# A change to a kernel

A Trainium2 kernel in raw Bass. Each change is traced through the code before it is run; then its result is given, and at the end why.

## The inputs

The reference program's inputs, by name, type and shape:

~~~text
L0_attn_x: float32 [2, 2048, 128]
L0_attn_time_decay: float32 [128]
L0_attn_time_first: float32 [128]
L0_attn_time_shift: float32 [1, 1, 128]
L0_attn_Wk: float32 [128, 128]
L0_attn_Wv: float32 [128, 128]
L0_attn_Wr: float32 [128, 128]
L0_attn_Wck: float32 [512, 128]
L0_attn_Wcv: float32 [128, 512]
L0_attn_Wcr: float32 [128, 128]
L0_attn_ln1_w: float32 [128]
L0_attn_ln1_b: float32 [128]
L0_attn_ln2_w: float32 [128]
L0_attn_ln2_b: float32 [128]
L0_ffn_w1_w: float32 [512, 128]
L0_ffn_w1_s: float32 [512]
L0_ffn_w2_w: float32 [512, 128]
L0_ffn_w2_s: float32 [512]
L0_ffn_h1_w: float32 [512, 512]
L0_ffn_h1_s: float32 [512]
L0_ffn_h2_w: float32 [512, 512]
L0_ffn_h2_s: float32 [512]
L0_ffn_w3_w: float32 [128, 512]
L0_ffn_w3_s: float32 [128]
L1_attn_W_in: float32 [128, 512]
L1_attn_conv_w: float32 [4, 1, 256]
L1_attn_conv_b: float32 [256]
L1_attn_W_x: float32 [256, 96]
L1_attn_W_dt: float32 [64, 256]
L1_attn_b_dt: float32 [256]
L1_attn_A_log: float32 [256, 16]
L1_attn_D: float32 [256]
L1_attn_W_out: float32 [256, 128]
L1_ffn_gate_w: float32 [128, 8]
L1_ffn_gate_b: float32 [8]
L1_ffn_w1: float32 [8, 128, 512]
L1_ffn_w3: float32 [8, 128, 512]
L1_ffn_w2: float32 [8, 512, 128]
~~~

## The kernel

This version passes the check below. Parts that the changes do not touch are left out, as marked.

~~~python
from contextlib import ExitStack, contextmanager
import concourse.bass as bass
from concourse import mybir
F32 = mybir.dt.float32
BF16 = mybir.dt.bfloat16
F16 = mybir.dt.float16
ALU = mybir.AluOpType
ACT = mybir.ActivationFunctionType
AX = mybir.AxisListType
P = 128
B = 2
T = 2048
# ... lines 13 to 15 left out
FC = FFN // P
# ... lines 17 to 21 left out
E = 8
EPS = 1e-5
WS = 64.0
# ... lines 25 to 44 left out
        def sb(name, shape, dt=F32, scope=ctx):
            return scope.enter_context(nc.sbuf_tensor(name, shape, dt))
# ... lines 47 to 117 left out
def finish(nc, ctx, src, outT):
    done = ctx.enter_context(nc.semaphore("out_done"))
# ... lines 120 to 132 left out
def phase_time_mix(nc, G):
    vec, X, XA, G2, col, ds = G.vec, G.X, G.XA, G.G2, G.col, G.ds
    mem = ExitStack()
    with mem:
        def sb(name, shape, dt=F32):
            return mem.enter_context(nc.sbuf_tensor(name, shape, dt))
# ... lines 139 to 162 left out
        S = mem.enter_context(semaphores_of_phase(nc, "tm_", names))
# ... lines 164 to 167 left out
        def _(sp):
            sp.dma_start(X[:, 0, 0:N], G.xT[:, 0, 0:N]).then_inc(S["x_row0"], 16)
            sp.dma_start(X[:, 1, 0:N], G.xT[:, 1, 0:N]).then_inc(S["x_row1"], 16)
            sp.wait_ge(S["x_row1"], 16)
            sp.dma_start(X[:, :, N:2 * N], G.xT[:, :, N:2 * N]).then_inc(G.x_loaded, 16)
            with sp.Fori(2, NT) as t:
                sp.wait_ge(G.x_loaded, t * 16 - 16)
                sp.dma_start(X[:, :, ds(t)], G.xT[:, :, ds(t)]).then_inc(G.x_loaded, 16)
            for dst, src in ((G.cvw[:, :, :], G.cv_w), (G.ternw[:, :, :], G.tern_w), (G.hidw[:, :, :, :], G.hid_w),
                             (G.w3w[:, :], G.w3_w)):
                sp.dma_start(dst, src).then_inc(G.ffn_loaded, 16)
            for dst, src in ((G.ssmw[:, :], G.ssm_w), (G.dtw[:, :], G.dt_w), (G.sel[:, :, :], G.selectors)):
                sp.dma_start(dst, src).then_inc(G.ssm_loaded, 16)
# ... lines 181 to 275 left out
        def _(act):
# ... lines 277 to 287 left out
            def inverse_roots(t):
                for b in range(B):
# ... lines 290 to 292 left out
                    nc.scalar.activation(lnv[:, b, N:2 * N], bank[:], ACT.Ln, bias=G.eps2_c,
                                         scale=1.0 + EPS).then_inc(S["logs"], 1)
# ... lines 295 to 299 left out
                    nc.scalar.activation(rstd[:, b, :], lnv[:, b, :], ACT.Exp, scale=-0.5).then_inc(S["rstd"], 1)
# ... lines 301 to 304 left out
            def ln2_inverse_root(t):
                for b in range(B):
# ... lines 307 to 312 left out
                    nc.scalar.activation(rstd[:, b, 0:N], lnv[:, b, 0:N], ACT.Exp, scale=-0.5).then_inc(S["rstd2"], 1)
# ... lines 314 to 368 left out
        def _(dve):
# ... lines 370 to 431 left out
            def sums(t):
                for b in range(B):
# ... lines 434 to 436 left out
                    nc.vector.tensor_tensor_scan(run[:, b, 2, 1:N + 1], fac[:, b, 0, :], fac[:, b, 1, :],
                                                 run[:, b, 2, 0:1], ALU.mult, ALU.add).then_inc(S["sums"], 1)
# ... lines 439 to 454 left out
            def numerators(t):
                for b in range(B):
                    dve.wait_ge(S["bv"], at(t, b))
                    nc.vector.tensor_tensor_scan(run[:, b, 3, 1:N + 1], fac[:, b, 0, :], bv[:, b, :],
                                                 run[:, b, 3, 0:1], ALU.mult, ALU.add).then_inc(S["numer"], 1)
            def blend(t):
# ... lines 461 to 469 left out
                for b in range(B):
                    dve.wait_ge(S["blend"], at(t, b))
                    nc.vector.tensor_tensor(o[:, b, :], o[:, b, :], run[:, b, 3, 0:N], ALU.add).then_inc(S["shift"], 1)
# ... lines 473 to 505 left out
def phase_ffn(nc, G):
# ... lines 507 to 510 left out
    with mem:
        def sb(name, shape, dt=F32):
            return mem.enter_context(nc.sbuf_tensor(name, shape, dt))
        scaled = sb("scaled2", [P, B, N])
# ... lines 515 to 544 left out
        Y = [mem.enter_context(nc.psum_tensor(f"pY2_{b}", [P, N], F32)) for b in range(B)]
# ... lines 546 to 557 left out
        S = mem.enter_context(semaphores_of_phase(nc, "ffn_", names))
# ... lines 559 to 563 left out
        GROUPS = 2 * B * FC
# ... lines 565 to 577 left out
        def _(pe):
# ... lines 579 to 635 left out
            def head_after(t, g, first):
                for b, f in KEYS_AFTER.get(g, ()):
                    if (b, f) == (0, 0):
                        pe.wait_ge(S["hidden"], nth(t - 1, B - 1, FC - 1))
# ... lines 640 to 645 left out
                if g in (2, 3):
                    if not first:
                        pe.wait_ge(S["scaledC"], at(t - 2, g - 2))
# ... lines 649 to 667 left out
            def body(t, first, last_):
                pe.wait_ge(S["w_low"], TERN)
                for b in range(B):
                    pe.wait_ge(S["z_low"], at(t, b))
                    for f in range(FC):
                        i = b * FC + f
                        if i >= 2:
                            pe.wait_ge(S["hidden"], t * (B * FC) + (i - 1))
# ... lines 676 to 682 left out
                        last.then_inc(S["up"], 1)
# ... lines 684 to 687 left out
                for g in range(GROUPS):
                    layer, b, o = group(g)
                    hi, lo, ready, up = ((A_hi, A_lo, S["hidden_low"], S["up1"]), (B_hi, B_lo, S["gelu1_low"], S["up2"]))[layer]
# ... lines 691 to 694 left out
                    elif BANK[g] < 3:
                        pe.wait_ge(S["hidden"], nth(t, B - 1, FC - 2 + BANK[g] // 2))
# ... lines 697 to 704 left out
                    last.then_inc(up, 1)
                    if not last_:
                        head_after(t + 1, g, first)
                for b in range(B):
                    if not last_:
                        pe.wait_ge(S["normedB"], at(t + 1, b))
                    elif not first:
                        pe.wait_ge(S["scaledC"], at(t - 1, b))
# ... lines 713 to 716 left out
                    last.then_inc(S["down"], 1)
# ... lines 718 to 724 left out
            for c in range(CB):
                pe.wait_ge(S["diag"], c + 1)
                nc.tensor.matmul(R[1 + c][:], G.ones, stage[:, c, :], start=True, stop=True).then_inc(S["spread"], 1)
# ... lines 728 to 743 left out
        def _(act):
            def square(b, src, done, ready, count, scale=1.0):
                act.wait_ge(ready, count)
                nc.scalar.activation(sq[:, b, :], src[:], ACT.Square, scale=scale).then_inc(done, 1)
            def inverse_root(b, src, variance, log, done, count):
# ... lines 749 to 751 left out
                nc.scalar.activation(rstd[:, b, :], lnv[:, b, :], ACT.Exp, scale=-0.5).then_inc(done, 1)
            def weights_high(i):
                w, hi, _ = weights[i]
                nc.scalar.activation(hi, w, ACT.Copy, scale=WS).then_inc(S["w_high"], 1)
            def key_relu(t, b, f, bank):
# ... lines 757 to 760 left out
                nc.scalar.activation(relu[:, i % 2, :], bank[:], ACT.Relu, scale=KS / (WS * WS)).then_inc(S["relus"], 1)
            def gate(t, b):
                act.wait_ge(S["gate_in"], at(t, b))
                nc.scalar.activation(rc[:, b, :], M[b][:], ACT.Tanh, scale=0.5 / WS).then_inc(S["gate"], 1)
# ... lines 765 to 776 left out
            def head():
# ... lines 778 to 780 left out
                nc.scalar.activation(w3_hi[:, :], Y[0][:], ACT.Copy, scale=WS).then_inc(S["w3_high"], 1)
# ... lines 782 to 826 left out
            def body(t, first, last_):
# ... lines 828 to 830 left out
                for b in range(B):
                    for f in range(FC):
                        i = b * FC + f
                        act.wait_ge(S["up"], nth(t, b, f))
                        if i >= 2:
                            act.wait_ge(S["hidden"], t * (B * FC) + (i - 1))
                        nc.scalar.activation(silu[:, i % 2, :], R[2 * (i % 2)][:], ACT.Silu,
                                             scale=col("w1_s", f)).then_inc(S["silus"], 1)
# ... lines 839 to 843 left out
                for g in range(GROUPS):
                    layer, b, o = group(g)
                    scales, up, done, low_before, low = (
                        ("h1_s", S["up1"], S["gelu1"], S["hidden_low"], S["gelu1_low"]),
                        ("h2_s", S["up2"], S["gelu2"], S["gelu1_low"], S["gelu2_low"]))[layer]
                    act.wait_ge(up, nth(t, b, o))
                    act.wait_ge(low if b else low_before, nth(t, b - 1 if b else B - 1, o))
                    nc.scalar.activation(stage[:, o, :], R[BANK[g]][:], ACT.Gelu, scale=col(scales, o)).then_inc(done, 1)
# ... lines 852 to 866 left out
            nc.scalar.activation(mix[:, 0, :], mix[:, 0, :], ACT.Exp, scale=-0.5).then_inc(G.ssm["rstd"], 1)
# ... lines 868 to 911 left out
        def _(dve):
# ... lines 913 to 917 left out
            def scale(b, src, ready, done, count, dst, factor=1.0):
# ... lines 919 to 921 left out
            def add_residual(t, b, scaled_, added):
                dve.wait_ge(scaled_, at(t, b))
                nc.vector.tensor_tensor(X[:, b, ds(t)], X[:, b, ds(t)], scaled[:, b, :], ALU.add).then_inc(added, 1)
            def mixing(t, rows_):
                if not isinstance(t, int) or t:
                    dve.wait_ge(S["keys"], nth(t - 1, B - 1, FC - 1))
                for b in rows_:
                    nc.vector.tensor_scalar(tsg[:, b, :], G2[:, b, ds(t)], col("time_shift"), col("ln2_b"),
                                            ALU.mult, ALU.add).then_inc(S["tsg"], 1)
                for b in rows_:
                    dve.wait_ge(S["tsg"], at(t, b))
                    nc.vector.scalar_tensor_tensor(out=mix[:, b, :], in0=G2[:, b, ds(t, 1)], scalar=G.one_m_ts,
                                                   in1=tsg[:, b, :], op0=ALU.mult, op1=ALU.add).then_inc(S["mixed"], 1)
# ... lines 935 to 952 left out
            def gated(t, b):
                dve.wait_ge(S["values"], at(t, b))
                dve.wait_ge(S["gate"], at(t, b))
                nc.vector.scalar_tensor_tensor(out=rc[:, b, :], in0=rc[:, b, :], scalar=1.0, in1=Y[b][:],
                                               op0=ALU.add, op1=ALU.mult).then_inc(S["gated"], 1)
            def residual(t, b):
                dve.wait_ge(S["gated"], at(t, b))
                nc.vector.scalar_tensor_tensor(out=z[:, b, :], in0=rc[:, b, :], scalar=0.5 / (WS * KS),
                                               in1=XA[:, b, ds(t)], op0=ALU.mult, op1=ALU.add).then_inc(S["residual"], 1)
# ... lines 962 to 1030 left out
            def body(t, first, last_):
                if not first and not last_:
                    mixing(t + 1, range(B))
                for i in range(B * FC + 1):
                    if i < B * FC:
                        b, f = i // FC, i % FC
                        dve.wait_ge(S["silus"], nth(t, b, f))
# ... lines 1038 to 1041 left out
                        nc.vector.scalar_tensor_tensor(out=stage[:, f, :], in0=R[2 * (i % 2) + 1][:],
                                                       scalar=col("w2_s", f), in1=silu[:, i % 2, :],
                                                       op0=ALU.mult, op1=ALU.mult).then_inc(S["hidden"], 1)
                    if i:
                        b, f = (i - 1) // FC, (i - 1) % FC
                        dve.wait_ge(S["hidden"], nth(t, b, f))
# ... lines 1048 to 1083 left out
            for c in range(CB):
                dve.wait_ge(S["spread"], c + 1)
# ... lines 1086 to 1117 left out
def phase_ssm(nc, G):
# ... lines 1119 to 1123 left out
    with mem:
        def sb(name, shape, dt=F32):
            return mem.enter_context(nc.sbuf_tensor(name, shape, dt))
# ... lines 1127 to 1134 left out
        scaled = sb("scaled3", [P, B, N])
# ... lines 1136 to 1151 left out
        S = G.ssm
# ... lines 1153 to 1176 left out
        def _(sp):
            sp.dma_start(G.gatew[:, :], G.gate_w).then_inc(G.gate_loaded, 16)
            w2 = G.moe_w2.rearrange("p (e u) m -> p e (u m)", e=E // 2)
            for i in range(PIECES):
                if i >= 2:
                    sp.wait_ge(S["w_low"], i - 1)
# ... lines 1183 to 1185 left out
        def _(pe):
            def prep(t, b, step):
                if step == 0:
                    wait_past(pe, S["relu"], chunk(t, b, 0) - 1)
                    wait_past(pe, S["scaledC"], at(t, b) - 3)
# ... lines 1191 to 1224 left out
            def next_stage(n):
                i, step = divmod(n, 2)
                if step == 0:
                    pe.wait_ge(S["addedC"], i + 1)
                    if i == 0:
                        pe.wait_ge(S["relu"], NT * B * CB)
                        pe.wait_ge(S["scaledC"], NT * B - 2)
# ... lines 1232 to 1242 left out
            def tail(t, b, step):
                if is_final(t):
                    pe.wait_ge((S["next_parked"], S["next_logs"])[step], EARLY)
                if step == 0:
# ... lines 1247 to 1251 left out
                    last.then_inc(S["down"], 1)
# ... lines 1253 to 1306 left out
        def _(act):
            def inverse_root(variance, log, done, t, b):
# ... lines 1309 to 1311 left out
                nc.scalar.activation(rstd[:, b, :], lnv[:, b, :], ACT.Exp, scale=-0.5).then_inc(done, 1)
            def prep(t, b, step):
# ... lines 1314 to 1349 left out
                elif step == 8:
                    act.wait_ge(S["magnitude"], chunk(t, b, CB - 1))
                    nc.scalar.activation(dtu[:, b, :, :], dtu[:, b, :, :], ACT.Exp, scale=-1.0).then_inc(S["expm"], 1)
# ... lines 1353 to 1355 left out
            def next_stage(n):
                i, step = divmod(n, 2)
                if step == 0:
                    act.wait_ge(S["next_centred"], i + 1)
                    if i == 0:
                        act.wait_ge(S["split3"], NT * B)
                        act.wait_ge(S["scaledC"], NT * B - 2)
# ... lines 1363 to 1367 left out
                else:
# ... lines 1369 to 1371 left out
                    nc.scalar.activation(sq[:, i % 2, :], sq[:, i % 2, :], ACT.Exp, scale=-0.5).then_inc(S["next_rstd"], 1)
            def tail(t, b, step):
                if step == 0:
# ... lines 1375 to 1377 left out
                    act.wait_ge(S["down"], at(t, b))
# ... lines 1379 to 1381 left out
            def decay(t, b, n):
                wait_past(act, S["scan"], slot_before(t, b, n))
                for c in range(CB):
                    last = nc.scalar.activation(dA[:, slot(b, n), c, :], dt[:, b, c, :], ACT.Exp,
                                                scale=negA[:, c, n:n + 1])
# ... lines 1387 to 1405 left out
            def split_weights(t, b, k):
                act.wait_ge(S[f"w_in{k}"], at(t, b) * 16)
                nc.scalar.activation(G.moe_hi[:, piece(t, b, k), :].rearrange("p a m -> p (a m)"), raw[:, k, :], ACT.Copy,
                                     scale=WS).then_inc(S["w_high"], 1)
                nc.scalar.activation(raw[:, k, :], raw[:, k, :], ACT.Copy, scale=WS).then_inc(S["w_scaled"], 1)
# ... lines 1411 to 1429 left out
        def _(pool):
# ... lines 1431 to 1447 left out
            def tail(t, b, step):
                if step == 0:
                    pool.wait_ge(S["y"], chunk(t, b, CB - 1))
                    wait_past(pool, S["down"], at(t, b) - 1)
                    nc.gpsimd.tensor_tensor(ygate[:, :, :], h[b][:, :, :], sgate[b][:, :, :], ALU.mult)\
                      .then_inc(S["ygated"], 1)
                elif step == 1:
                    pool.wait_ge(S["scaledC"], at(t, b))
# ... lines 1456 to 1461 left out
            def keep(t, b, n):
                nc.gpsimd.tensor_copy(carry[:, b, n, :], hs[:, slot(b, n), :, N - 1]).then_inc(S["kept"], 1)
# ... lines 1464 to 1489 left out
        def _(dve):
# ... lines 1491 to 1497 left out
            def tail(t, b, step):
                if step == 0:
                    dve.wait_ge(S["acc"], state(t, b, DST - 1))
                    for c in range(CB):
                        nc.vector.scalar_tensor_tensor(out=h[b][:, c, :], in0=h[b][:, c, :], scalar=col("D", c),
                                                       in1=YB[c][:], op0=ALU.mult, op1=ALU.add).then_inc(S["y"], 1)
                elif step == 1:
                    dve.wait_ge(S["rstdC"], at(t, b))
                    wait_past(dve, S["addedC"], at(t, b) - B)
                    nc.vector.tensor_tensor(scaled[:, b, :], Q[0][:], rstd[:, b, :], ALU.mult)\
                      .then_inc(S["scaledC"], 1)
            def scan(t, b, n):
# ... lines 1510 to 1512 left out
                wait_past(dve, S["kept"], slot_before(t, b, n))
# ... lines 1514 to 1543 left out
            nc.vector.tensor_reduce(wsum[:, :], G.wout, AX.X, ALU.add).then_inc(S["wsum"], 1)
# ... lines 1545 to 1557 left out
            for c in range(CB):
                dve.wait_ge(S["magnitude"], c + 1)
                nc.vector.tensor_scalar(dt[:, 0, c, :], YB[c][:], col("b_dt", c), 0.0, ALU.add, ALU.max)\
# ... lines 1561 to 1563 left out
            nc.vector.tensor_tensor(dt[:, 0, :, :], dt[:, 0, :, :], dtu[:, 0, :, :], ALU.add).then_inc(S["dt"], 1)
# ... lines 1565 to 1569 left out
def phase_moe(nc, G):
    vec, X, ds = G.vec, G.X, G.ds
    mem = ExitStack()
    TC = N // P
    GROUPS = NT * B
    CHUNKS = GROUPS * TC
    PAIRS = 2 * CHUNKS
    ROWS = 2 * P
    TILES = (PAIRS * P + E * (ROWS - 1)) // ROWS
    COLS = 2 * TILES
    UNITS = 2 * TILES
    PARTS = 8
    PP = PAIRS // PARTS
# ... lines 1583 to 1589 stand in the diff
    with mem:
        def sb(name, shape, dt=F32):
# ... lines 1592 to 1605 stand in the diff
        keep = sb("keep4", [P, E, CHUNKS], F16)
        rev = sb("rev4", [P, E])
        sq = sb("sq4", [P, 2, N])
        lnv = rstd = sq
        xn = G.convw[:, :, :, :].rearrange("p c k m -> p c (k m)")
        xt = sb("xt4", [P, 2, TC, 2 * P], F16)
        logits = sb("logits4", [P, E, CHUNKS])
        best = sb("best4", [P, 2, CHUNKS])
        equal = sb("equal4", [P, E, CHUNKS])
        first = sb("first4", [P, CHUNKS])
        picks = sb("picks4", [P, 2, E, CHUNKS])
        gap = sb("gap4", [P, CHUNKS])
        ratio = sb("ratio4", [P, CHUNKS])
        logs2 = sb("logs2_4", [P, CHUNKS])
        share = sb("share4", [P, CHUNKS])
        squared_share = sb("squared_share4", [P, CHUNKS])
        chosen = sb("chosen4", [P, E, CHUNKS], F16)
        so_far = sb("so_far4", [P, E, CHUNKS], F16)
        grid = sb("grid4", [P, E, GRID])
        tiles_of = sb("tiles_of4", [P, E])
        tiles_to = sb("tiles_to4", [P, E])
        tiles_from = sb("tiles_from4", [P, E])
        one8 = sb("one8_4", [P, E])
        place = sb("place4", [P, E, CHUNKS])
# ... lines 1630 to 1635 stand in the diff
        past = sb("past4", [1, TILES, E])
# ... lines 1637 to 1646 stand in the diff
        xn_hi, xn_lo = (g[:, k * PARTED:(k + 1) * PARTED, :, :].rearrange("p s r d -> p s (r d)") for k in range(2))
        x16 = sb("x16_4", [P, 2, 2, ROWS], F16)
        silu = sb("silu4", [P, 2, 2 * ROWS])
        hid = sb("hid4", [P, HR, 2 * ROWS])
        hid_hi = sb("hid_hi4", [P, HR, 2 * ROWS], F16)
        hid_lo = sb("hid_lo4", [P, HR, 2 * ROWS], F16)
        y = sb("y4", [P, YR, 2, P])
        w13_hi, w13_lo = G.moe_hi[:, 0:E, :], G.moe_lo[:, 0:E, :]
        w2_hi, w2_lo = (w[:, E:, :].rearrange("p u m -> p (u m)").rearrange("p (e m) -> p e m", e=E)
                        for w in (G.moe_hi, G.moe_lo))
        room = sb("room4", [P, PAIRS * (P + 3 * COLS)], F16)
        low_hot = room[:, 0:PAIRS * P].rearrange("p (k l) -> p k l", k=PAIRS)
        hot_soon = room[:, PAIRS * P:PAIRS * (P + 3 * SOON)].rearrange("p (k w c) -> p k w c", k=PAIRS, w=3)
        hot_late = room[:, PAIRS * (P + 3 * SOON):].rearrange("p (k w c) -> p k w c", k=PAIRS, w=3)
        back = room[:, 0:2 * PAIRS * P].bitcast(F32).rearrange("p (k c d) -> p k c d", k=2, c=CHUNKS)
        scaled = sq
        total = hid[:, :, :].rearrange("p r (j d) -> p r j d", j=TC)
        sums = sb("sums4", [P, CHUNKS])
        minus = sb("minus4", [P, CHUNKS])
        var = sb("var4", [P, CHUNKS])
        scale = sb("scale4", [P, CHUNKS])
        R1 = mem.enter_context(nc.psum_tensor("pR1_4", [P, 2, N], F32))
        R3 = mem.enter_context(nc.psum_tensor("pR3_4", [P, 2, N], F32))
        XG = mem.enter_context(nc.psum_tensor("pX4", [P, 2, N], F32))
        Y = mem.enter_context(nc.psum_tensor("pY4", [P, 2, N], F32))
        turns = [w[:, :, :].rearrange("p b n -> p (b n)").rearrange("p (j m) -> p j m", j=TC) for w in (R3, Y)]
        scores = XG[:, 0, 0:CHUNKS * E].rearrange("p (c e) -> p e c", e=E)
        rank = XG[:, 1, 0:E * CHUNKS].rearrange("p (e c) -> p e c", e=E)
        counts = R1[:, 0, 0:E]
        listed_soon, listed_late = Y[:, 0, 0:2 * SOON], Y[:, 1, 0:2 * LATE]
        names = ("lanes lanes_in consts "
# ... lines 1678 to 1685 stand in the diff
        def tile_of(i):
            return i % B, ds(i // B)
        def slab(i):
            return slice(i * TC, (i + 1) * TC)
        def late(i):
            return i - EARLY
        @block.sync
        def _(sp):
            by_part = rows.rearrange("(p c) d -> p c d", c=CHUNKS)
            for i in range(GROUPS):
# ... lines 1696 to 1706 stand in the diff
                sp.dma_start(G.outT[:, b, t], X[:, b, t]).then_inc(S["stored"], 16)
            sp.wait_ge(S["stored"], GROUPS * 16)
        @block.tensor
        def _(pe):
            def product(out, w_hi, w_lo, x_hi, x_lo, start, stop):
                nc.tensor.matmul(out, w_hi, x_hi, start=start, stop=False)
                nc.tensor.matmul(out, w_hi, x_lo, start=False, stop=False)
                return nc.tensor.matmul(out, w_lo, x_hi, start=False, stop=stop)
            def centre(i):
                b, t = tile_of(i)
                nc.tensor.matmul(R1[:, i % 2, :], G.centre, X[:, b, t], start=True, stop=True).then_inc(S["centred"], 1)
# ... lines 1718 to 1723 left out
            def score(i):
                if late(i) >= 0:
                    pe.wait_ge(S["normed"], late(i) + 1)
                for j in range(TC):
                    c = i * TC + j
# ... lines 1729 to 1731 left out
            def turn(i):
# ... lines 1733 to 1736 left out
                for j in range(TC):
# ... lines 1738 to 1752 left out
            pe.wait_ge(S["rows_out"], GROUPS)
# ... lines 1754 to 1762 left out
            for q in range(PARTS):
                pe.wait_ge(S["hot_part"], 1)
                pe.wait_ge(S["hot_pair"], 1)
                pe.wait_ge(S["hot_low"], q + 1)
# ... lines 1767 to 1769 left out
            last.then_inc(S["listed"], 1)
            for q in range(QUARTERS):
                pe.wait_ge(S["hot_part"], q + 2)
                pe.wait_ge(S["hot_pair"], q + 2)
# ... lines 1774 to 1776 left out
            last.then_inc(S["listed"], 1)
            def x_turn(i):
                pe.wait_ge(S[f"gathered{i % GR}"], 32 * (i // GR + 1))
                if i >= 2:
                    pe.wait_ge(S["x_in"], i - 1)
# ... lines 1782 to 1785 left out
                last.then_inc(S["x_turned"], 1)
            def of_expert(w, e, m):
                return w[:, bass.ds(e, 1), m].rearrange("p a m -> p (a m)")
            def up(n, e):
                i, u = divmod(n, 2)
                if u == 0:
                    pe.wait_ge(S["x_in"], i + 1)
                if n >= 2:
                    pe.wait_ge(S["hidden"], n - 1)
# ... lines 1795 to 1799 left out
                last.then_inc(S["up"], 1)
            def down(n, e):
                i, u = divmod(n, 2)
                pe.wait_ge(S["hid_low"], n + 1)
                if u == 0 and i >= 2:
                    pe.wait_ge(S["y_out"], i - 1)
# ... lines 1806 to 1815 left out
                last.then_inc(S["down"], 1)
            def expert_of(i):
                return pe.value_load(expert[0:1, i:i + 1], min_val=0, max_val=E - 1)
            pe.wait_ge(S["expert"], 1)
# ... lines 1820 to 1831 left out
            for i in range(GROUPS):
                pe.wait_ge(S["scaledC"], i + 1)
# ... lines 1834 to 1838 left out
                last.then_inc(S["turnedC"], 1)
        @block.scalar
        def _(act):
# ... lines 1842 to 1844 left out
            def inverse_root(i):
# ... lines 1846 to 1848 left out
                nc.scalar.activation(rstd[:, i % 2, :], lnv[:, i % 2, :], ACT.Exp, scale=-0.5).then_inc(S["rstd"], 1)
# ... lines 1850 to 1855 left out
            def put_rows(i):
# ... lines 1857 to 1859 left out
                most = TC // 2 if i < GROUPS - 2 else TC
# ... lines 1861 to 1867 left out
            for i in range(2, GROUPS):
# ... lines 1869 to 1872 left out
            put_rows(GROUPS - 2)
            put_rows(GROUPS - 1)
# ... lines 1875 to 1879 left out
            nc.scalar.activation(share[:, :], logs2[:, :], ACT.Exp, scale=-1.0).then_inc(S["share"], 1)
            act.wait_ge(S["hot_col"], 1)
            nc.scalar.activation(hot_soon[:, :, 1, :], hot_soon[:, :, 0, :], ACT.Identity, scale=part_f[:, 0:1])\
              .then_inc(S["hot_part"], 1)
            for q in range(QUARTERS):
                k = slice(q * QP, (q + 1) * QP)
                act.wait_ge(S["hot_col"], q + 2)
                nc.scalar.activation(hot_late[:, k, 1, :], hot_late[:, k, 0, :], ACT.Identity, scale=part_f[:, 0:1])\
                  .then_inc(S["hot_part"], 1)
            def hid_high(n):
                act.wait_ge(S["hidden"], n + 1)
                if n >= HR:
                    act.wait_ge(S["down"], n - HR + 1)
                nc.scalar.activation(hid_hi[:, n % HR, :], hid[:, n % HR, :], ACT.Copy).then_inc(S["hid_high"], 1)
# ... lines 1894 to 1900 stand in the diff
                i, u = divmod(n, 2)
                act.wait_ge(S["up"], n + 1)
                if n >= 2:
                    act.wait_ge(S["hidden"], n - 1)
                nc.scalar.activation(silu[:, u, :], R1[:, u, :], ACT.Silu, scale=1.0 / WS).then_inc(S["silus"], 1)
                if n >= 1:
                    hid_high(n - 1)
                if u == 0 and i >= 2:
                    put_y(i - 2)
            hid_high(UNITS - 1)
            act.preload_act_table_set("natural_log_exp_and_others")
            put_y(TILES - 2)
            put_y(TILES - 1)
            def spread(i):
                act.wait_ge(S["minus"], i + 1)
                for j in range(TC):
                    c = i * TC + j
                    last = nc.scalar.activation(xn[:, i % 2, j * P:(j + 1) * P], total[:, i % 4, j, :], ACT.Square,
                                                bias=minus[:, c:c + 1], accum_out=var[:, c:c + 1])
                last.then_inc(S["squaredC"], 1)
            def inverse_spread(i):
                act.wait_ge(S["weighted"], i + 1)
                nc.scalar.activation(var[:, slab(i)], var[:, slab(i)], ACT.Ln, bias=G.eps_c, scale=1.0 / P)\
                  .then_inc(S["logC"], 1)
                act.wait_ge(S["logC"], i + 1)
                nc.scalar.activation(var[:, slab(i)], var[:, slab(i)], ACT.Exp, scale=-0.5).then_inc(S["rstdC"], 1)
            for i in range(GROUPS + 1):
                if i < GROUPS:
                    spread(i)
                if i >= 1:
                    inverse_spread(i - 1)
# ... lines 1932 to 1939 stand in the diff
                    pool.wait_ge(S["turned"], i - PARTED + 1)
                nc.gpsimd.tensor_tensor(xn_lo[:, i % PARTED, :], G.normed[i], xn_hi[:, i % PARTED, :], ALU.subtract)\
                  .then_inc(S["xn_low"], 1)
            def gather(i):
                if i >= GR:
                    pool.wait_ge(S["x_turned"], i - GR + 1)
                for r in range(2):
                    nc.gpsimd.indirect_dma_start(
                        g[:, i % GR, r, :], None, rows,
                        bass.IndirectOffsetOnAxis(ap=source[:, 2 * i + r:2 * i + r + 1], axis=0))\
                      .then_inc(S[f"gathered{i % GR}"], 16)
            for r in range(2):
# ... lines 1952 to 1985 stand in the diff
            nc.vector.tensor_copy(ident16[:, :], G.ident).then_inc(S["lanes_in"], 1)
            dve.wait_ge(S["lanes_in"], 2)
            nc.vector.memset(keep[:, :, 0], 0.0)
            nc.vector.tensor_copy(lane_h[:, :], lane_f[:, :])
            nc.vector.tensor_scalar(rev[:, :], lane_f[:, 0:E], -1.0, float(E), ALU.mult, ALU.add)
            nc.vector.tensor_scalar(later[:, :], lane_f[:, :], part_f[:, 0:1], -1.0, ALU.is_le, ALU.mult)\
              .then_inc(S["consts"], 1)
            dve.wait_ge(S["consts"], 1)
            nc.vector.tensor_scalar(part_f[:, :], part_f[:, :], 1.0, None, ALU.add).then_inc(S["lanes_in"], 1)
            def normalise(i):
# ... lines 1996 to 2000 left out
            def put_rows(i):
# ... lines 2002 to 2004 left out
                nc.vector.tensor_copy(xt[:, i % 2, TC // 2:, :], turns[i % 2][:, TC // 2:, :]).then_inc(S["rows_out2"], 1)
# ... lines 2006 to 2009 left out
            gate_b = vec[:, VECS["gate_b"]:VECS["gate_b"] + E].unsqueeze(2).to_broadcast([P, E, CHUNKS])
            rev_all = rev[:, :].unsqueeze(2).to_broadcast([P, E, CHUNKS])
            def over_experts(v):
                return v.unsqueeze(1).to_broadcast([P, E, CHUNKS])
            def last_expert(v):
                return v.rearrange("p e c -> p c e")
            dve.wait_ge(S["scores"], GROUPS)
            nc.vector.tensor_tensor(logits[:, :, :], scores, gate_b, ALU.add).then_inc(S["logits"], 1)
# ... lines 2018 to 2030 left out
            nc.vector.scalar_tensor_tensor(out=logits[:, :, :], in0=picks[:, 0, :, :], scalar=-BIG, in1=logits[:, :, :],
                                           op0=ALU.mult, op1=ALU.add).then_inc(S["masked"], 1)
# ... lines 2033 to 2059 left out
            nc.vector.tensor_reduce(tiles_of[:, :], grid[:, :, :], AX.X, ALU.add).then_inc(S["tiles_of"], 1)
# ... lines 2061 to 2076 left out
            nc.vector.tensor_reduce(pos[:, :].rearrange("p (k c) -> p k c", k=2),
                                    placed[:, :, :, :].rearrange("p k e c -> p k c e"), AX.X, ALU.add)\
              .then_inc(S["pos"], 1)
            dve.wait_ge(S["pos"], 1)
            nc.vector.tensor_copy(pos_i[:, :], pos[:, :]).then_inc(S["pos_i"], 1)
# ... lines 2082 to 2086 left out
            nc.vector.scalar_tensor_tensor(out=low_h[:, :], in0=col_h[:, :], scalar=-float(P), in1=pos[:, :],
                                           op0=ALU.mult, op1=ALU.add).then_inc(S["low_h"], 1)
            dve.wait_ge(S["low_h"], 1)
            def column(hot, k, first_, count):
                n = k.stop - k.start
                nc.vector.tensor_tensor(hot[:, k, 0, :], lane_h[:, first_:first_ + count].unsqueeze(1).to_broadcast([P, n, count]),
                                        col_h[:, k].unsqueeze(2).to_broadcast([P, n, count]), ALU.is_equal)\
                  .then_inc(S["hot_col"], 1)
            def pair(hot, k, count, made):
                dve.wait_ge(S["hot_col"], made)
                nc.vector.tensor_tensor(hot[:, k, 2, :], hot[:, k, 0, :],
                                        lane_h[:, k].unsqueeze(2).to_broadcast([P, k.stop - k.start, count]), ALU.mult)\
                  .then_inc(S["hot_pair"], 1)
            column(hot_soon, slice(0, PAIRS), 0, SOON)
            for q in range(PARTS):
                k = slice(q * PP, (q + 1) * PP)
                nc.vector.tensor_tensor(low_hot[:, k, :], lane_h[:, :].unsqueeze(1).to_broadcast([P, PP, P]),
                                        low_h[:, k].unsqueeze(2).to_broadcast([P, PP, P]), ALU.is_equal)\
                  .then_inc(S["hot_low"], 1)
                if q == 0:
                    pair(hot_soon, slice(0, PAIRS), SOON, 1)
            column(hot_late, slice(0, QP), SOON, LATE)
            def sources(listed, c, n):
                dve.wait_ge(S["listed"], n + 1)
                count = c.stop - c.start
                by_part, by_pair = listed[:, 0:count], listed[:, count:2 * count]
                nc.vector.tensor_scalar(second[:, c], by_pair, float(CHUNKS), -float(CHUNKS), ALU.is_ge, ALU.mult)\
# ... lines 2114 to 2120 stand in the diff
                nc.vector.scalar_tensor_tensor(out=from_f[:, c], in0=from_f[:, c], scalar=-float(CHUNKS), in1=second[:, c],
# ... lines 2122 to 2143 stand in the diff
            dve.wait_ge(S["past"], 1)
            nc.vector.tensor_reduce(expert_f[:, :], past[:, :, :], AX.X, ALU.add).then_inc(S["expert_f"], 1)
# ... lines 2146 to 2152 stand in the diff
                dve.wait_ge(S["x_turned"], i + 1)
                if i >= 2:
                    dve.wait_ge(S["up"], 2 * i - 2)
                nc.vector.tensor_copy(x16[:, i % 2, :, :].rearrange("p w s -> p (w s)"), XG[:, i % 2, :])\
                  .then_inc(S["x_in"], 1)
            def hid_low_part(n):
                dve.wait_ge(S["hid_high"], n + 1)
                if n >= HR:
                    dve.wait_ge(S["down"], n - HR + 1)
                nc.vector.tensor_tensor(hid_lo[:, n % HR, :], hid[:, n % HR, :], hid_hi[:, n % HR, :], ALU.subtract)\
                  .then_inc(S["hid_low"], 1)
            take_x(0)
            for n in range(UNITS):
                i, u = divmod(n, 2)
                dve.wait_ge(S["silus"], n + 1)
                if n >= HR:
                    dve.wait_ge(S["hid_low"], n - HR + 1)
                nc.vector.scalar_tensor_tensor(out=hid[:, n % HR, :], in0=R3[:, u, :], scalar=1.0 / WS,
                                               in1=silu[:, u, :], op0=ALU.mult, op1=ALU.mult).then_inc(S["hidden"], 1)
                if u == 0 and i + 1 < TILES:
                    take_x(i + 1)
                if n >= 1:
# ... lines 2175 to 2181 stand in the diff
                    c = i * TC + j
                    last = nc.vector.scalar_tensor_tensor(out=total[:, i % 4, j, :], in0=back[:, 1, c, :],
                                                          scalar=ratio[:, c:c + 1], in1=back[:, 0, c, :],
                                                          op0=ALU.mult, op1=ALU.add, accum_out=sums[:, c:c + 1])
                last.then_inc(S["summed"], 1)
                dve.wait_ge(S["summed"], i + 1)
                nc.vector.tensor_scalar(minus[:, slab(i)], sums[:, slab(i)], -1.0 / P, None, ALU.mult)\
                  .then_inc(S["minus"], 1)
            def weigh(i):
                dve.wait_ge(S["squaredC"], i + 1)
                nc.vector.tensor_tensor(var[:, slab(i)], var[:, slab(i)], squared_share[:, slab(i)], ALU.mult)\
                  .then_inc(S["weighted"], 1)
            def scale_of(i):
# ... lines 2195 to 2214 stand in the diff
    from concourse.bass_utils import run_bass_kernel_spmd
    a = {k: np.asarray(v) for k, v in inputs.items()}
    def chunks(v):
        return v.reshape(-1, P).T
    def rows(w):
        return w.reshape(-1, P, w.shape[-1]).transpose(1, 0, 2)
    L0, L1, F0, F1 = "L0_attn_", "L1_attn_", "L0_ffn_", "L1_ffn_"
    vecs = np.concatenate([
        a[L0 + "time_first"][:, None], a[L0 + "time_shift"].reshape(P, 1), a[L0 + "ln1_w"][:, None],
        a[L0 + "ln1_b"][:, None], a[L0 + "ln2_w"][:, None], a[L0 + "ln2_b"][:, None],
        chunks(a[F0 + "w1_s"]), chunks(a[F0 + "w2_s"]), chunks(a[F0 + "h1_s"]), chunks(a[F0 + "h2_s"]),
# ... lines 2226 to 2229 left out
    ], axis=1)
    wxs = a[L1 + "W_x"]
    wxs = np.concatenate([wxs[:, 0:DTR]] + [wxs[:, DTR:]] * 3, axis=1)
# ... lines 2233 to 2236 left out
    arrays = {
        "xT": a[L0 + "x"].transpose(2, 0, 1),
        "vecs": vecs,
        "att_w": np.concatenate([a[L0 + w].T for w in ("Wk", "Wv", "Wr", "Wcr", "Wck")], axis=1).reshape(P, 8, P),
        "cv_w": rows(a[L0 + "Wcv"].T),
        "tern_w": np.stack([a[F0 + "w1_w"].T, a[F0 + "w2_w"].T], axis=1),
        "hid_w": np.stack([rows(a[F0 + "h1_w"].T), rows(a[F0 + "h2_w"].T)], axis=1),
        "w3_w": a[F0 + "w3_w"],
        "ssm_w": np.concatenate([a[L1 + "W_in"], rows(wxs).reshape(P, -1), rows(a[L1 + "W_out"]).reshape(P, -1)],
                                axis=1),
        "dt_w": a[L1 + "W_dt"],
        "moe_w13": np.concatenate([a[F1 + "w1"], a[F1 + "w3"]], axis=2).transpose(1, 0, 2),
# ... lines 2249 to 2263 left out
~~~

## The check

Each version is built for the chip and then run in the instruction-level simulator with its race detector on. The run must end, and the outputs must be finite and agree with the reference within bounds. A version can fail by a data race, a semaphore race, a deadlock, NaN or inf, wrong values, a read of memory that it has not written, or a refusal by the build. The simulator fills memory that was never written with NaN and refuses most reads of bytes that still belong to an earlier tile.

## Change 1, to the kernel above

~~~diff
--- before.py
+++ after.py
@@ -1583,7 +1583,7 @@
     QUARTERS = 4
     QP = PAIRS // QUARTERS
     GRID = B * T // ROWS
-    AHEAD, GR, HR, YR = 6, 8, 4, 4
+    AHEAD, GR, HR, YR = 3, 8, 4, 4
     SOON, LATE = 16, COLS - 16
     LAG = 3
     BIG = 1e30
@@ -1592,14 +1592,12 @@
             return mem.enter_context(nc.sbuf_tensor(name, shape, dt))
         I32, U32 = mybir.dt.int32, mybir.dt.uint32
         rows = nc.dram_tensor("moe_rows", (P * CHUNKS, 2 * P), F16, kind="Internal").ap()
-        outs = nc.dram_tensor("moe_outs", (P * (PAIRS + COLS), P), F32, kind="Internal").ap()
+        outs = nc.dram_tensor("moe_outs", (TILES * ROWS, P), F32, kind="Internal").ap()
         lanes = sb("lanes4", [P, P], I32)
         lane_f = sb("lane_f4", [P, P])
         lane_h = sb("lane_h4", [P, P], F16)
         part = sb("part4", [P, 1], I32)
         part_f = sb("part_f4", [P, 1])
-        spare = sb("spare4", [P, COLS], I32)
-        spare_f = sb("spare_f4", [P, COLS])
         ones16 = sb("ones16_4", [P, P], F16)
         ident16 = sb("ident16_4", [P, P], F16)
         later = sb("later4", [P, P], F16)
@@ -1630,6 +1628,7 @@
         placed = sb("placed4", [P, 2, E, CHUNKS])
         pos = sb("pos4", [P, PAIRS])
         pos_i = sb("pos_i4", [P, PAIRS], I32)
+        row_of = sb("row_of4", [P, PAIRS], U32)
         col_i = sb("col_i4", [P, PAIRS], I32)
         col_h = sb("col_h4", [P, PAIRS], F16)
         low_h = sb("low_h4", [P, PAIRS], F16)
@@ -1637,10 +1636,8 @@
         expert_f = sb("expert_f4", [1, TILES])
         expert = sb("expert4", [1, TILES], I32)
         row_f = sb("row_f4", [P, COLS])
-        empty = sb("empty4", [P, COLS])
         second = sb("second4", [P, COLS])
         from_f = sb("from_f4", [P, COLS])
-        to = sb("to4", [P, COLS], U32)
         source = sb("source4", [P, COLS], U32)
         g = sb("g4", [P, GR, 2, 2 * P], F16)
         PARTED = GR // 2
@@ -1678,8 +1675,8 @@
                  "centred squared variance logs rstd normed xn_high xn_low scores turned rows_out rows_out2 rows_in0 rows_in1 "
                  "logits best1 equal1 code1 first1 picks1 masked best2 equal2 code2 first2 picks2 gap ratio logs2 share squared_share "
                  "chosen so_far ranked counted grid tiles_of tiles_to tiles_from place placed pos pos_i col_i col_h low_h "
-                 "past expert_f expert hot_col hot_part hot_pair hot_low listed row_f empty second from_f to source "
-                 "gathered0 gathered1 gathered2 gathered3 gathered4 gathered5 gathered6 gathered7 scattered0 scattered1 scattered2 scattered3 x_turned x_in up silus hidden hid_high hid_low down y_out "
+                 "past expert_f expert hot_col hot_part hot_pair hot_low listed row_f second from_f row_of source "
+                 "gathered0 gathered1 gathered2 gathered3 gathered4 gathered5 gathered6 gathered7 kept0 kept1 kept2 kept3 x_turned x_in up silus hidden hid_high hid_low down y_out "
                  "back0 back1 back2 back3 back4 back5 back6 back7 summed minus squaredC weighted logC rstdC scale scaledC turnedC addedC stored").split()
         S = mem.enter_context(semaphores_of_phase(nc, "moe_", names))
         block = mem.enter_context(nc.Block())
@@ -1696,11 +1693,10 @@
                 sp.wait_ge(S["rows_out"], i + 1)
                 sp.wait_ge(S["rows_out2"], min(i + 1, GROUPS - 2))
                 sp.dma_start(by_part[:, slab(i), :], xt[:, i % 2, :, :]).then_inc(S[f"rows_in{i % 2}"], 16)
-            for r in range(YR):
-                sp.wait_ge(S[f"scattered{r}"], 32 * len(range(r, TILES, YR)))
-            by_pair = outs[0:P * PAIRS, :].rearrange("(p k c) d -> p k c d", k=2, c=CHUNKS)
-            for i in range(GROUPS):
-                sp.dma_start(back[:, :, slab(i), :], by_pair[:, :, slab(i), :]).then_inc(S[f"back{i}"], 16)
+            by_tile = outs.rearrange("(i r p) d -> i p r d", i=TILES, r=2)
+            for i in range(TILES):
+                sp.wait_ge(S["y_out"], i + 1)
+                sp.dma_start(by_tile[i, :, :, :], y[:, i % YR, :, :]).then_inc(S[f"kept{i % YR}"], 16)
             for i in range(GROUPS):
                 b, t = tile_of(i)
                 sp.wait_ge(S["addedC"], i + 1)
@@ -1894,7 +1890,7 @@
             def put_y(i):
                 act.wait_ge(S["down"], 2 * i + 2)
                 if i >= YR:
-                    act.wait_ge(S[f"scattered{i % YR}"], 32 * (i // YR))
+                    act.wait_ge(S[f"kept{i % YR}"], 16 * (i // YR))
                 nc.scalar.activation(y[:, i % YR, :, :].rearrange("p r d -> p (r d)"), Y[:, i % 2, 0:2 * P], ACT.Copy,
                                      scale=1.0 / WS).then_inc(S["y_out"], 1)
             for n in range(UNITS):
@@ -1932,8 +1928,7 @@
         @block.gpsimd
         def _(pool):
             nc.gpsimd.iota(lanes[:, :], [[1, P]], base=0, channel_multiplier=0)
-            nc.gpsimd.iota(part[:, :], [[0, 1]], base=0, channel_multiplier=1)
-            nc.gpsimd.iota(spare[:, :], [[P, COLS]], base=P * PAIRS + PAIRS, channel_multiplier=1).then_inc(S["lanes"], 1)
+            nc.gpsimd.iota(part[:, :], [[0, 1]], base=0, channel_multiplier=1).then_inc(S["lanes"], 1)
             for i in range(GROUPS):
                 pool.wait_ge(S["xn_high"], i + 1)
                 if i >= PARTED:
@@ -1952,34 +1947,26 @@
                 pool.wait_ge(S[f"rows_in{r}"], GROUPS // 2 * 16)
             def lists(i):
                 return 1 if 2 * i < SOON else 2
-            for i in range(AHEAD):
+            for i in range(TILES):
                 pool.wait_ge(S["source"], lists(i))
+                if i >= AHEAD:
+                    pool.wait_ge(S["up"], 2 * (i - AHEAD) + 1)
                 gather(i)
-            for i in range(TILES):
-                if i + AHEAD < TILES:
-                    pool.wait_ge(S["source"], lists(i + AHEAD))
-                    gather(i + AHEAD)
-                pool.wait_ge(S["to"], lists(i))
-                pool.wait_ge(S["y_out"], i + 1)
-                for r in range(2):
-                    nc.gpsimd.indirect_dma_start(
-                        outs, bass.IndirectOffsetOnAxis(ap=to[:, 2 * i + r:2 * i + r + 1], axis=0),
-                        y[:, i % YR, r, :], None).then_inc(S[f"scattered{i % YR}"], 16)
+            pool.wait_ge(S["row_of"], 1)
+            for r in range(YR):
+                pool.wait_ge(S[f"kept{r}"], 16 * len(range(r, TILES, YR)))
             for i in range(GROUPS):
-                pool.wait_ge(S["scale"], i + 1)
-                if i >= 2:
-                    pool.wait_ge(S["turnedC"], i - 1)
-                for j in range(TC):
-                    c = i * TC + j
-                    last = nc.gpsimd.tensor_scalar(scaled[:, i % 2, j * P:(j + 1) * P], total[:, i % 4, j, :],
-                                                   minus[:, c:c + 1], scale[:, c:c + 1], ALU.add, ALU.mult)
-                last.then_inc(S["scaledC"], 1)
+                for c in range(i * TC, (i + 1) * TC):
+                    for k in range(2):
+                        nc.gpsimd.indirect_dma_start(
+                            back[:, k, c, :], None, outs,
+                            bass.IndirectOffsetOnAxis(ap=row_of[:, k * CHUNKS + c:k * CHUNKS + c + 1], axis=0))\
+                          .then_inc(S[f"back{i}"], 16)
         @block.vector
         def _(dve):
             dve.wait_ge(S["lanes"], 1)
             nc.vector.tensor_copy(lane_f[:, :], lanes[:, :])
-            nc.vector.tensor_copy(part_f[:, :], part[:, :])
-            nc.vector.tensor_copy(spare_f[:, :], spare[:, :]).then_inc(S["lanes_in"], 1)
+            nc.vector.tensor_copy(part_f[:, :], part[:, :]).then_inc(S["lanes_in"], 1)
             nc.vector.memset(ones16[:, :], 1.0)
             nc.vector.memset(keep[:, :, :], 1.0)
             nc.vector.memset(one8[:, :], 1.0)
@@ -2114,7 +2101,7 @@
                   .then_inc(S["second"], 1)
                 nc.vector.tensor_copy(row_f[:, c], by_pair).then_inc(S["row_f"], 1)
                 dve.wait_ge(S["second"], n + 1)
-                dve.wait_ge(S["row_f"], 2 * n + 1)
+                dve.wait_ge(S["row_f"], n + 1)
                 nc.vector.scalar_tensor_tensor(out=from_f[:, c], in0=by_part, scalar=float(CHUNKS), in1=row_f[:, c],
                                                op0=ALU.mult, op1=ALU.add).then_inc(S["from_f"], 1)
                 dve.wait_ge(S["from_f"], 2 * n + 1)
@@ -2122,22 +2109,11 @@
                                                op0=ALU.add, op1=ALU.add).then_inc(S["from_f"], 1)
                 dve.wait_ge(S["from_f"], 2 * n + 2)
                 nc.vector.tensor_scalar(source[:, c], from_f[:, c], 0.0, None, ALU.max).then_inc(S["source"], 1)
-            def targets(listed, c, n):
-                by_part = listed[:, 0:c.stop - c.start]
-                nc.vector.scalar_tensor_tensor(out=empty[:, c], in0=by_part, scalar=0.0, in1=spare_f[:, c],
-                                               op0=ALU.is_equal, op1=ALU.mult).then_inc(S["empty"], 1)
-                nc.vector.scalar_tensor_tensor(out=row_f[:, c], in0=by_part, scalar=float(PAIRS), in1=row_f[:, c],
-                                               op0=ALU.mult, op1=ALU.add).then_inc(S["row_f"], 1)
-                dve.wait_ge(S["empty"], n + 1)
-                dve.wait_ge(S["row_f"], 2 * n + 2)
-                nc.vector.scalar_tensor_tensor(out=to[:, c], in0=row_f[:, c], scalar=-float(PAIRS), in1=empty[:, c],
-                                               op0=ALU.add, op1=ALU.add).then_inc(S["to"], 1)
             sources(listed_soon, slice(0, SOON), 0)
             for q in range(1, QUARTERS):
                 column(hot_late, slice(q * QP, (q + 1) * QP), SOON, LATE)
                 pair(hot_late, slice((q - 1) * QP, q * QP), LATE, q + 1)
             pair(hot_late, slice((QUARTERS - 1) * QP, PAIRS), LATE, QUARTERS + 1)
-            targets(listed_soon, slice(0, SOON), 0)
             nc.vector.tensor_tensor(past[:, :, :], tiles_to[0:1, :].unsqueeze(1).to_broadcast([1, TILES, E]),
                                     lane_f[0:1, 0:TILES].unsqueeze(2).to_broadcast([1, TILES, E]), ALU.is_le)\
               .then_inc(S["past"], 1)
@@ -2146,7 +2122,7 @@
             dve.wait_ge(S["expert_f"], 1)
             nc.vector.tensor_scalar(expert[:, :], expert_f[:, :], float(E - 1), None, ALU.min).then_inc(S["expert"], 1)
             sources(listed_late, slice(SOON, COLS), 1)
-            targets(listed_late, slice(SOON, COLS), 1)
+            nc.vector.tensor_copy(row_of[:, :], pos[:, :]).then_inc(S["row_of"], 1)
             dve.wait_ge(S["share"], 1)
             nc.vector.tensor_tensor(squared_share[:, :], share[:, :], share[:, :], ALU.mult).then_inc(S["squared_share"], 1)
             def take_x(i):
@@ -2175,7 +2151,7 @@
                     hid_low_part(n - 1)
             hid_low_part(UNITS - 1)
             def add_up(i):
-                dve.wait_ge(S[f"back{i}"], 16)
+                dve.wait_ge(S[f"back{i}"], 2 * TC * 16)
                 if i >= 4:
                     dve.wait_ge(S["scaledC"], i - 3)
                 for j in range(TC):
@@ -2195,20 +2171,26 @@
                 dve.wait_ge(S["rstdC"], i + 1)
                 nc.vector.tensor_tensor(scale[:, slab(i)], var[:, slab(i)], share[:, slab(i)], ALU.mult)\
                   .then_inc(S["scale"], 1)
+            def scale_rows(i):
+                dve.wait_ge(S["scale"], i + 1)
+                if i >= 2:
+                    dve.wait_ge(S["turnedC"], i - 1)
+                for j in range(TC):
+                    c = i * TC + j
+                    last = nc.vector.tensor_scalar(scaled[:, i % 2, j * P:(j + 1) * P], total[:, i % 4, j, :],
+                                                   minus[:, c:c + 1], scale[:, c:c + 1], ALU.add, ALU.mult)
+                last.then_inc(S["scaledC"], 1)
             def add_out(i):
                 b, t = tile_of(i)
                 dve.wait_ge(S["turnedC"], i + 1)
                 nc.vector.tensor_tensor(X[:, b, t], X[:, b, t], R1[:, i % 2, :], ALU.add).then_inc(S["addedC"], 1)
             dve.wait_ge(S["squared_share"], 1)
-            for i in range(GROUPS + 4):
-                if i < GROUPS:
-                    add_up(i)
-                if 1 <= i <= GROUPS:
-                    weigh(i - 1)
-                if 2 <= i <= GROUPS + 1:
-                    scale_of(i - 2)
-                if i >= 4:
-                    add_out(i - 4)
+            for i in range(GROUPS):
+                add_up(i)
+                weigh(i)
+                scale_of(i)
+                scale_rows(i)
+                add_out(i)
 def kernel(**inputs):
     import numpy as np
     import concourse.bacc as bacc
~~~

### Trace

1. The diff, in order.
   - `AHEAD` goes from 6 to 3.
   - `outs` becomes `(TILES * ROWS, P)`. `spare`, `spare_f`, `empty` and `to` go, and `row_of` [P, PAIRS] U32 comes.
   - Semaphores: `empty`, `to` and `scattered0..3` go; `row_of` and `kept0..3` come.
   - SP: the `back` loads go, and a store per tile from `y` to `outs` on `kept{i % YR}` comes.
   - ACT `put_y`: waits on `kept` at 16 per reuse.
   - Pool: the `lanes` increment moves to the `part` iota. Gathers are throttled by `up`. Scatters and the scaling go; 64 indirect gathers into `back` come.
   - DVE: the `lanes_in` increment moves to the `part_f` copy, and the `row_f` wait becomes `n + 1`. `targets` goes, `row_of` is copied from `pos`, and `add_up` waits for `2 * TC * 16`. `scale_rows` is new, and the last loop is unrolled into five calls per trip.

2. Sizes. The uses of `TC` and the eight `back` names fit N = 512, NT = 4, TC = 4. That gives GROUPS = 8, CHUNKS = 32, PAIRS = 64, TILES = 10232 // 256 = 39, COLS = 78 and UNITS = 78. `outs` has 9984 rows. SBUF falls: four [P, 78] four-byte buffers go and one [P, 64] comes. Space closes.

3. Start-up counts. `lanes` still gets one increment, now on the second iota. `lanes_in` gets one from the `part_f` copy and one from `ident16`, which meets `wait_ge(S["lanes_in"], 2)`. The later in-place add gives the third. Nothing printed reads `spare_f` any more. Closed.

4. `row_f` count. Without `targets`, `sources` increments `row_f` once per call, so n = 0 needs 1 and n = 1 needs 2, which is `n + 1`. `from_f` still makes two per call (waits 1, 2, 3, 4). Closed.

5. Can the throttle on gathers lock up? `gather(3)` waits `up >= 1`, `gather(8)` waits `up >= 11` and `gather(38)` waits `up >= 71`. The consumer `x_turn(j)` waits `x_in >= j - 1`, meaning `take_x(j - 2)`. DVE issues that after `hidden` of unit 2(j - 3), which itself needs `up >= 2(j - 3) + 1`. So the throttle asks only for what `x_turn(j)` already required, and adds no cycle. The slot guard `x_turned >= i - GR + 1` stands, and `gathered` still gets 32 per tile. Closed.

6. Stores. `by_tile[i]` is [128, 2, 128], and so is `y[:, i % YR, :, :]`. SP waits `y_out >= i + 1`. `put_y(4)` waits `kept0 >= 16` and `put_y(38)` waits `kept2 >= 144`, which is nine earlier stores of slot 2. A slot's next store follows its next `put_y`, so at most one DMA per semaphore is in flight. Pool's final waits are 160, 160, 160 and 144, totalling 39 stores. They cover every row of `outs` before the gathers read it. The Trainium skill's DMA page says only the full count shows that the data landed, and the full count is what is awaited. Closed.

7. Does `pos` name the right row? `low_h = -P * col_h + pos` is matched against lanes, and `col_h` against columns. Pair position 128·col + low therefore sits in tile col // 2, r = col % 2, partition low. The store puts that at row 256·i + 128·r + p, which equals `pos`. `row_of[:, k * CHUNKS + c]` follows the `(k c)` layout of `pos`. The copy to U32 follows DVE's `pos` wait, and Pool waits `row_of >= 1`. The gather has the form of the existing `rows` gather. The lines making `col_h` are left out, but the listing depends on the same split. Closed.

8. Does writing `back` overlap live data? `back` takes 16384 of `room`'s 23168 F16 elements, over the hot lists. `row_of` follows `sources(listed_late, ...)`, which waits `listed >= 2`, after PE's last list read. Each `back{i}` receives 8 DMAs of 16 = 128, and `add_up` waits 128. Closed.

9. New DVE `scale_rows`: SBUF operands and two per-partition fp32 scalars, legal for VectorE. It waits `scale >= i + 1` and, from i = 2, `turnedC >= i - 1`, covering reuse of `scaled[:, i % 2]`. `scaledC` then feeds PE, and `add_out(i)` waits `turnedC >= i + 1`. Taken alone, this closes.

10. The DVE loop order against ACT. DVE now runs `add_up(i)`, `weigh(i)`, `scale_of(i)`, `scale_rows(i)`, `add_out(i)` in one trip. ACT is unchanged: `for i in range(GROUPS + 1)`, `spread(i)` if `i < GROUPS`, then `inverse_spread(i - 1)` if `i >= 1`. Does `scale_of(0)` get its value before DVE must move on?
   - DVE trip 0: `add_up(0)` passes at `back0` = 128 and raises `minus` to 1.
   - ACT trip 0: `spread(0)` waits `minus >= 1`, passes and raises `squaredC` to 1. There is no `inverse_spread` in this trip.
   - DVE: `weigh(0)` waits `squaredC >= 1`, passes and raises `weighted` to 1.
   - DVE: `scale_of(0)` runs `dve.wait_ge(S["rstdC"], i + 1)`, so it needs `rstdC >= 1`.
   - ACT trip 1: `spread(1)` comes first and runs `act.wait_ge(S["minus"], i + 1)`, so it needs `minus >= 2`.
   - `minus` = 2 comes only from `add_up(1)`, in DVE trip 1, behind `scale_of(0)`.
   - `rstdC` = 1 comes only from `inverse_spread(0)`, behind `spread(1)` in ACT's stream.

11. Could another engine break the circle? Only DVE's `add_up` increments `minus`, and only ACT's `inverse_spread` increments `rstdC`. Each engine runs its stream in order, so a wait holds what is behind it. The removed loop issued `add_up(1)` before `scale_of(0)`: it ran `scale_of(i - 2)` at trip i, so ACT's one-trip lag was met. The new loop drops that lag while ACT keeps it. PE and SP wait on `scaledC` and `addedC`, downstream of the stop.

12. Ranking. Steps 3 to 9 found nothing that fails earlier: stores, gathers, row numbers and operands all close. The circle in step 10 does not depend on data or timing, and is reached in the first group of the final stage. DVE is forecast to stop at `rstdC >= 1` and ACT at `minus >= 2`, so the run does not end.

Verdict before the run: it deadlocks (chance of passing: 2 in 100).

### Result

The version deadlocked.

~~~text
DeadlockException: Deadlock detected!
simulate(): machine quiescent with 62 timeline(s) still parked — deadlock:
  core 0 I-14636: parked on SemWait { wait: SyncWait { sync_type: semaphore, id: 204, ant_name: Some("moe_scaledC"), wait_mode: sem_ge_imm, wait_value: Some(1), wait_reg: None }, receive_overhead_ns: 29 }
  core 0 I-15330: parked on SemWait { wait: SyncWait { sync_type: semaphore, id: 198, ant_name: Some("moe_minus"), wait_mode: sem_ge_imm, wait_value: Some(2), wait_reg: None }, receive_overhead_ns: 8 }
[cut]
~~~

## Trying a fix

Step 10 found it. `moe_minus` at 2 is ACT's `spread(1)`; `moe_scaledC` at 1 fits PE's wait downstream. The cut hides DVE's `rstdC` wait. ACT must issue `inverse_spread(i)` before `spread(i + 1)`; mending ACT keeps the new DVE loop whole.

~~~diff
--- before.py
+++ after.py
@@ -1921,9 +1921,7 @@
                 act.wait_ge(S["logC"], i + 1)
                 nc.scalar.activation(var[:, slab(i)], var[:, slab(i)], ACT.Exp, scale=-0.5).then_inc(S["rstdC"], 1)
-            for i in range(GROUPS + 1):
-                if i < GROUPS:
-                    spread(i)
-                if i >= 1:
-                    inverse_spread(i - 1)
+            for i in range(GROUPS):
+                spread(i)
+                inverse_spread(i)
         @block.gpsimd
         def _(pool):
~~~

`inverse_spread(0)` now needs only `weighted` at 1, which DVE raises before its `rstdC` wait, so each group completes before the next. Both engines still make eight increments per semaphore. The stricter order adds no overlapping access to `var`, `xn` or `total`. What remains is a second fault hidden behind the stop: the left-out PE lines before `turnedC`, or a race between the new gathers into `back` and the reads of it in `add_up(1)` and later. Both look unlikely. Chance of passing: 85 in 100.

The patched version passed the check.

The run confirms that ACT's new order ends the deadlock and that the new stores, gathers and `scale_rows` pass together; none was tested alone, and the patched version was not run on a chip. The patch cures the fault. It gives up ACT's one-trip lag, so groups go strictly one after another, which the change's DVE loop already asked for. DVE's loop could be mended instead (not run), issuing `add_up(i + 1)`, where that group exists, before `scale_of(i)`.

## Why change 1 failed

Each engine runs its own stream in order, and a wait holds what follows it, so no wait may need an increment that can come only after it. The old DVE loop ran `scale_of(i - 2)` after `add_up(i)`, which met ACT's lag. A chip would hang as well (not run); the Trainium skill's page on debugging hangs names unsatisfiable semaphore waits as a cause.

The trace in hindsight. The forecast was right, for the right cause. Step 10 decided it and holds, and step 11 holds in that no other engine raises `minus` or `rstdC`. Step 7 noted that the lines making `col_h` are left out; the patched version, which leaves stores, gathers and row numbers as they are, settles that doubt and the others closed in steps 3 to 9 for the simulator.

To carry over. When the order of calls in one engine's loop changes, walk as many trips as the lag in its partner engines' loops spans, and check that no wait needs an increment that can come only after that wait.
